# A change to a kernel

A Trainium2 kernel in raw Bass. Each change is traced through the code before it is run; then its result is given, and at the end why.

## The inputs

From the reference program:

~~~python
kernel_name = 'mk_gnn_ffn_d1_gnn_r16_0338d9'
~~~

The reference program's inputs, by name, type and shape:

~~~text
x: float32 [625, 768]
src: int32 [20000]
dst: int32 [20000]
L0_gnn_W1: float32 [768, 1024]
L0_gnn_a_src1: float32 [4, 256]
L0_gnn_a_dst1: float32 [4, 256]
L0_gnn_b1: float32 [1024]
L0_gnn_g1: float32 [1024]
L0_gnn_be1: float32 [1024]
L0_gnn_Wr1: float32 [768, 1024]
L0_gnn_br1: float32 [1024]
L0_gnn_W2: float32 [1024, 768]
L0_gnn_a_src2: float32 [1, 768]
L0_gnn_a_dst2: float32 [1, 768]
L0_gnn_b2: float32 [768]
L0_gnn_g2: float32 [768]
L0_gnn_be2: float32 [768]
L0_gnn_Wr2: float32 [1024, 768]
L0_gnn_br2: float32 [768]
L0_ffn_ln1_g: float32 [768]
L0_ffn_ln1_b: float32 [768]
L0_ffn_ln2_g: float32 [768]
L0_ffn_ln2_b: float32 [768]
L0_ffn_Wq: float32 [12, 768, 64]
L0_ffn_Wk: float32 [12, 768, 64]
L0_ffn_Wv: float32 [12, 768, 64]
L0_ffn_Wp: float32 [768, 768]
L0_ffn_bp: float32 [768]
L0_ffn_Wg: float32 [768, 8]
L0_ffn_W1: float32 [8, 768, 3072]
L0_ffn_b1: float32 [8, 3072]
L0_ffn_W2: float32 [8, 3072, 768]
L0_ffn_b2: float32 [8, 768]
~~~

## The kernel

This version passes the check below. Parts that the changes do not touch are left out, as marked.

~~~python
from contextlib import ExitStack
import concourse.bass as bass
from concourse import mybir
F32, F16, I32, U32 = mybir.dt.float32, mybir.dt.float16, mybir.dt.int32, mybir.dt.uint32
ACT = mybir.ActivationFunctionType
ALU = mybir.AluOpType
AX_X = mybir.AxisListType.X
BIG = 1e30
BANK = 512
SLOT = 2 * BANK
SLOTS = 4
EARLY_RES2 = 2
# ... lines 13 to 16 left out
def item_plan(T, HEADS, FH, FC):
# ... lines 18 to 53 left out
    plan += [(("OT", t), "D") for t in range(T)]
    for t in range(T + 3):
        if t < T:
            plan.append((("proj", t), "D"))
        if 2 <= t < T + 2:
            plan.append((("h2T", t - 2), "A"))
        if t >= 3:
            plan.append((("gate", t - 3), "A"))
    plan += [(("rank",), "D"), (("ids0",), "D"), (("ids",), "D")]
    return plan
def gnn_moe_kernel(nc, x, src, dst, g_W1, g_as1, g_ad1, g_b1, g_g1, g_be1, g_Wr1, g_br1, g_W2, g_as2, g_ad2,
                   g_b2, g_g2, g_be2, g_Wr2, g_br2, ln1_g, ln1_b, ln2_g, ln2_b, Wq, Wk, Wv, Wp, bp, Wg,
                   W1, b1, W2, b2, out):
    N, D = x.shape
    NE = src.shape[0]
    P = 125
    T = N // P
    HEADS, HID = g_as1.shape
    HC = HEADS * HID
    FH, _, HS = Wq.shape
    E, _, DF = W1.shape
    KD, KH = D // 128, HC // 128
# ... lines 76 to 85 left out
    NB = T + E - 1
# ... lines 87 to 96 left out
    with ExitStack() as ctx:
        def sem(name):
            return ctx.enter_context(nc.semaphore(name))
# ... lines 100 to 103 left out
        psum = ctx.enter_context(nc.psum_tensor("psum", [128, SLOTS * SLOT], F32))
        def A(slot, at, n, parts=128):
            return area[0:parts, slot * SW + at:slot * SW + at + n]
        def v3(ap, a):
            return ap.rearrange("p (a b) -> p a b", a=a)
        T_ = low[:, 0:TW]
        X_ = low[0:P, TW:TW + XW]
# ... lines 111 to 113 left out
        h1T = [v3(T_[:, q * KH * (N + 1) // 2:(q + 1) * KH * (N + 1) // 2].bitcast(F16), KH) for q in range(2)]
        tok = v3(X_, T)
# ... lines 116 to 120 left out
        def parts(slot, n):
            return [A(slot, q * n // 2, n // 2).bitcast(F16) for q in range(2)]
# ... lines 123 to 127 left out
        oh_src = A(5, 0, AHEAD_G * J * NP // 2, P).bitcast(F16)
        oh_dst = A(5, AHEAD_G * J * NP // 2, AHEAD_G * J * 64, P).bitcast(F16)
        iota16 = A(2, 3556, 313, P).bitcast(F16)
        zero16 = A(2, 3869, BANK // 2).bitcast(F16)
# ... lines 132 to 139 left out
        distance = A(2, 4125, NP // 2, P).bitcast(F16)
# ... lines 141 to 149 left out
        wq_parts = [T_[:, q * KD * D // 2:(q + 1) * KD * D // 2].bitcast(F16) for q in range(2)]
# ... lines 151 to 153 left out
        OT = [v3(T_[:, q * KD * (N + 1) // 2:(q + 1) * KD * (N + 1) // 2].bitcast(F16), KD) for q in range(2)]
        hT = [v3(A(4, q * KD * (N + 1) // 2, KD * (N + 1) // 2).bitcast(F16), KD) for q in range(2)]
        assert KD * (N + 1) <= KD * D and T == 5
        QW, KW = T * 64, FC * NP // 2
# ... lines 158 to 160 left out
        QT = [[v3(q_places[2 * h + part].bitcast(F16), T) for part in range(2)] for h in range(FH)]
        KT = [v3(A(3, part * KW, KW).bitcast(F16), FC) for part in range(2)]
        Vt = [v3(A(2, part * T * D // 2, T * D // 2, P).bitcast(F16), T) for part in range(2)]
        O = v3(A(0, 0, T * D, P), T)
        causal = A(3, 2 * KW, N, P)
        bp_row = A(3, 2 * KW + N, D, P)
# ... lines 167 to 170 left out
        attT = [[v3(A(4, at + part * T * 64, T * 64, P).bitcast(F16), T) for part in range(2)]
                for at in (0, T * 128)]
        n2 = v3(A(5, 0, T * D, P), T)
        h2T = v3(A(4, 0, KD * N), KD)
        b2_rows = A(2, 4096, D, 64 + E)
        b1_rows = A(3, 2 * KW + N + D + P + QW + 1, CW, 112)
        assert 2 * KW + N + D + P + QW + 1 + CW <= SW and E * C == 48
        W1W, W2W = KD * CW // 2, CK * D // 2
        w1_s = [[v3(A(c, q * W1W, W1W).bitcast(F16), KD) for q in range(2)] for c in range(C)]
        w2_s = [[v3(A(c, 2 * W1W + q * W2W, W2W).bitcast(F16), CK) for q in range(2)] for c in range(C)]
# ... lines 181 to 191 left out
        ht = [v3(carve(D // 2).bitcast(F16), KD) for _ in range(2)]
        hid = [carve(CW) for _ in range(2)]
        hidT = [[v3(carve(CW // 2).bitcast(F16), CK) for _ in range(2)] for _ in range(2)]
# ... lines 195 to 225 left out
        wg_s = small(128, KD, E)
# ... lines 227 to 234 left out
        at2 = [5120]
        def scratch(parts, *shape):
            n = shape[0] * (shape[1] if len(shape) == 2 else 1)
            v = A(2, at2[0], n, parts)
            at2[0] += n
            assert at2[0] <= SW
            return v3(v, shape[0]) if len(shape) == 2 else v
        lg, sel, cum = scratch(P, T, E), scratch(P, T, E), scratch(P, T + 1, E)
        tmx, pos_f = scratch(P, T), scratch(P, T)
        iota8, desc8, zero8, least8 = (scratch(P, E) for _ in range(4))
        nblk, nblk_sum, start, active, active_sum, order, base8, junk8 = (scratch(P, E) for _ in range(8))
# ... lines 246 to 252 stand in the diff
        here16 = v3(scratch(P, T * NB // 2).bitcast(F16), T)
        ids_f = scratch(128, NB)
        id16 = scratch(P, (T + 1) // 2).bitcast(F16)[:, 0:T]
        far, spot0 = scratch(P, T), scratch(P, T)
        row_hot, row_hot0 = (v3(A(2, q * T * 64, T * 64, P).bitcast(F16), T) for q in range(2))
        b2_parts = T_[0:112, 3760:3760 + D // 2].bitcast(F16)
        ids_all = T_[:, 3760 + D // 2:3760 + D // 2 + NB + 3].bitcast(U32)
        ids_now, ids_next, ids_first = (T_[:, 3760 + D // 2 + NB + k:3760 + D // 2 + NB + k + 1].bitcast(U32)
                                        for k in (3, 4, 5))
        assert KD * (N + 1) <= 3760 and 3760 + D // 2 + NB + 6 <= 4400
        b1_parts = T_[0:112, 4400:4400 + CW // 2].bitcast(F16)
        b1_pick = T_[0:112, 4400 + CW // 2:4400 + CW // 2 + E * C // 2].bitcast(F16)
# ... lines 265 to 271 left out
        made = sem("made")
# ... lines 273 to 291 left out
        g_high, g_low = sem("g_high"), sem("g_low")
        w_high, w_low = sem("w_high"), sem("w_low")
        h1_high, hT_high, hT_low, OT_high = sem("h1_high"), sem("hT_high"), sem("hT_low"), sem("OT_high")
        inverted = sem("inverted")
        sc_exp, part_high = sem("sc_exp"), sem("part_high")
        y1_ok, routed, n2_out, total_out = sem("y1_ok"), sem("routed"), sem("n2_out"), sem("total_out")
        raw_in = [sem(f"raw_in{q}") for q in range(RING)]
        high_ok, low_ok = sem("high_ok"), sem("low_ok")
        hthi_ok = sem("hthi_ok")
        turned_ok = sem("turned_ok")
        xt_in, xt_used, xtT, ht_ok = sem("xt_in"), sem("xt_used"), sem("xtT"), sem("ht_ok")
        hid_mm, hid_cp, hid_tr, hid_relu, hid_used = (sem(n) for n in ("hid_mm", "hid_cp", "hid_tr", "hid_relu", "hid_used"))
# ... lines 304 to 312 stand in the diff
        def free(pe, name):
            if item[name] >= SLOTS:
                who, n = emptied[item[name] - SLOTS]
                pe.wait_ge(act_emptied if who == "A" else dve_emptied, n)
        def done(eng, name):
            eng.wait_ge(made, item[name] + 1)
        def was_emptied(eng, name):
            who, n = emptied[item[name]]
            eng.wait_ge(act_emptied if who == "A" else dve_emptied, n)
        def tview(name, k, n, parts=128):
            return v3(place(name, k * 128, parts), k)[:, :, 0:n]
        def bcast(row, parts):
# ... lines 325 to 343 left out
        def expert_blocks(eng, convert, converted, first_tokens, block_steps, block_end):
# ... lines 345 to 349 left out
            with eng.Fori(0, blocks) as b:
                e = eng.value_load(tab[0:1, 0, bass.ds(b, 1)], min_val=0, max_val=E - 1)
                a = eng.value_load(tab[0:1, 1, bass.ds(b, 1)], min_val=0, max_val=E - 1)
# ... lines 353 to 372 left out
        def _(sp):
            sp.dma_start(edge_i[:, 0, :], src.rearrange("(g n) -> g n", g=G)).then_inc(edges_in, 16)
            sp.dma_start(edge_i[:, 1, :], dst.rearrange("(g n) -> g n", g=G)).then_inc(edges_in, 16)
            for t in range(T):
                for r0, r1 in ((0, 112), (112, P)):
                    sp.dma_start(tok[r0:r1, t, :], x[t * P + r0:t * P + r1, :]).then_inc(x_in[t], 16)
# ... lines 379 to 387 left out
            sp.dma_start(wg_s[:, :, :], Wg.rearrange("(k p) e -> p k e", p=128)).then_inc(small_in, 16)
# ... lines 389 to 416 left out
            sp.dma_start(bp_row, bcast(bp, P)).then_inc(late_in, 16)
            for p0 in (0, 64):
                sp.dma_start(b2_rows[p0:p0 + E, :], b2).then_inc(late_in, 16)
            for p0, chunks in ((0, C), (E * C, 2), (64, C)):
                for c in range(chunks):
                    sp.dma_start(b1_rows[p0 + c * E:p0 + (c + 1) * E, :], b1[:, c * CW:(c + 1) * CW]).then_inc(late_in, 16)
# ... lines 423 to 446 left out
            sp.wait_ge(routed, 1)
            blocks = sp.value_load(nblocks[0:1, 0:1], min_val=1, max_val=NB)
            with sp.Fori(0, blocks) as b:
                e = sp.value_load(tab[0:1, 0, bass.ds(b + 1, 1)], min_val=0, max_val=E - 1)
                a = sp.value_load(tab[0:1, 1, bass.ds(b + 1, 1)], min_val=0, max_val=E - 1)
# ... lines 452 to 460 left out
        def _(pool):
            n = [0]
            def link(ins):
                n[0] += 1
                ins.then_inc(pstep, 1)
                pool.wait_ge(pstep, n[0])
# ... lines 467 to 482 left out
            def inverse_root(t0, t1):
                norms[0] += 1
                pool.wait_ge(var_ok, norms[0])
                link(pool.tensor_scalar(rstd[:, t0:t1], mv[:, t0:t1, 1], EPS, None, ALU.add))
# ... lines 487 to 503 left out
            link(pool.tensor_tensor(row2["be2"], row2["be2"], row2["br2"], ALU.add))
            def inverse_root_twice(t):
# ... lines 506 to 508 left out
                link(pool.tensor_scalar(once, var, EPS, None, ALU.add))
# ... lines 510 to 512 left out
                link(pool.tensor_scalar(square, square, EPS, None, ALU.add))
                link(pool.tensor_tensor(square, square, half[:, t:t + 1], ALU.pow))
                pool.tensor_tensor(twice, once, square, ALU.mult).then_inc(rstd_ok, 1)
            def shift_x(t):
                pool.wait_ge(x2_in[t], 32)
                pool.tensor_tensor(total[:, t, :], total[:, t, :], row2["be2"], ALU.add).then_inc(epi_b, 1)
# ... lines 519 to 528 left out
                inverse_root_twice(t)
            pool.wait_ge(w_low, 2)
            link(pool.memset(A(5, 0, 19 * QW), 0.0))
            link(pool.memset(A(4, KD * D, 4 * QW), 0.0))
            pool.memset(q_places[-1], 0.0).then_inc(zeroed, 1)
            pool.wait_ge(w_low, 3)
            link(pool.memset(causal, 0.0))
            link(pool.affine_select(out=causal[:, N - P:N], in_=causal[:, N - P:N], compare_op=ALU.is_ge, fill=-BIG,
                                    base=0, pattern=[[-1, P]], channel_multiplier=1))
            pool.wait_ge(hT_low, T)
            link(pool.memset(ones16, 1.0))
            link(pool.memset(before, 1.0))
# ... lines 541 to 546 stand in the diff
            link(pool.iota(token_id, pattern=[[P, T]], base=-NOWHERE, channel_multiplier=1,
                           allow_small_or_imprecise_dtypes=True))
            link(pool.tensor_copy(id16, token_id))
            link(pool.iota(first_rows, pattern=[[BR, NB + 1]], base=0, channel_multiplier=0,
                           allow_small_or_imprecise_dtypes=True))
            link(pool.iota(iota128, pattern=[[1, 128]], base=0, channel_multiplier=0,
                           allow_small_or_imprecise_dtypes=True))
            link(pool.iota(block_no, pattern=[[1, NB]], base=0, channel_multiplier=0, allow_small_or_imprecise_dtypes=True))
            link(pool.iota(iota8, pattern=[[1, E]], base=0, channel_multiplier=0, allow_small_or_imprecise_dtypes=True))
            pool.iota(desc8, pattern=[[-1, E]], base=E, channel_multiplier=0,
                      allow_small_or_imprecise_dtypes=True).then_inc(consts, 1)
            done(pool, ("KT", FC - 1))
# ... lines 559 to 571 left out
            def fetch_tokens(column, copies):
                pool.tensor_copy(ids_next, column).then_inc(ids_copied, 1)
                pool.wait_ge(ids_copied, copies)
                pool.sem_inc(go, 1)
                pool.indirect_dma_start(xt, None, n2_dram, bass.IndirectOffsetOnAxis(ap=ids_next, axis=0),
                                        bounds_check=N - 1, oob_is_err=False).then_inc(xt_in, 16)
            def fetch_rest(column, copies):
                pool.tensor_copy(ids_now, column).then_inc(ids_copied, 1)
                pool.wait_ge(ids_copied, copies)
                pool.sem_inc(go, 1)
                pool.indirect_dma_start(y_o, None, total_dram, bass.IndirectOffsetOnAxis(ap=ids_now, axis=0),
                                        bounds_check=N - 1, oob_is_err=False).then_inc(rest_in, 16)
            def send_rows():
# ... lines 585 to 591 stand in the diff
            pool.wait_ge(routed, 1)
            blocks = pool.value_load(nblocks[0:1, 0:1], min_val=1, max_val=NB)
            pool.wait_ge(total_out, ROWS_OUT)
            pool.wait_ge(ht_ok, 1)
            fetch_tokens(ids_all[:, 2:3], 1)
            with pool.Fori(0, blocks) as b:
                pool.wait_ge(y_cp, b + 1)
                pool.sem_inc(go, 1)
                send_rows()
                pool.wait_ge(y_out, b * 16 + 16)
                pool.sem_inc(go, 1)
                fetch_rest(ids_all[:, bass.ds(b + 1, 1)], b * 2 + 2)
                pool.wait_ge(ht_ok, b + 2)
                pool.sem_inc(go, 1)
# ... lines 606 to 608 left out
            pool.sem_inc(go, 1)
            send_rows()
            pool.wait_ge(y_out, blocks * 16 + 16)
            pool.sem_inc(go, 1)
            pool.wait_ge(xt_in, blocks * 16 + 32)
            pool.sem_inc(go, 1)
        @block.scalar
        def _(act):
# ... lines 617 to 631 left out
            for d in range(T):
# ... lines 633 to 636 left out
                act.sem_inc(distance_ok[d], 1)
                act.sem_inc(src_act_ready[d], 1)
                with act.Fori(0, groups) as i:
# ... lines 640 to 643 left out
                    act.sem_inc(act_turn, 1)
# ... lines 645 to 647 left out
                copy(("xl1", d), xl1[:, d, :], place(("xl1", d), HC, P))
# ... lines 649 to 656 left out
            def xl2_copy(t):
                done(act, ("xl2", t))
                emptied_by(("xl2", t), act.activation(xl2[:, t, :], place(("xl2", t), D, P), ACT.Copy, scale=1.0 / SCALE_UP))
# ... lines 660 to 665 left out
            for layer, heads in ((1, HEADS), (2, 1)):
# ... lines 667 to 678 left out
                for i in range(n + 2):
# ... lines 680 to 684 left out
                    def source_row(h):
                        copy(("src_row", layer, h), src_row[h % 2], place(("src_row", layer, h), N, P))
                    if i < n:
# ... lines 688 to 690 left out
                        if t == 0:
                            was_emptied(act, ("src_row", layer, h))
# ... lines 693 to 701 left out
                    if layer == 1 and i == 2:
                        copy(("res1", 0), res1_early[0], place(("res1", 0), HC, P))
# ... lines 704 to 706 left out
                    if layer == 1 and i - 2 in RES1_HALVES:
                        t, q = RES1_HALVES[i - 2]
                        copy(("res1", t, q), res1_early[t][:, q * BANK:(q + 1) * BANK], place(("res1", t, q), BANK, P))
                    if layer == 2 and i == 2:
                        for t in range(EARLY_RES2):
                            done(act, ("res2", t))
                            emptied_by(("res2", t), act.activation(res2_early[t], place(("res2", t), D, P), ACT.Copy,
# ... lines 714 to 718 left out
            def V_high(t):
                done(act, ("V", t))
                act.activation(Vt[0][:, t, :], place(("V", t), D, P), ACT.Copy, scale=1.0 / SCALE_UP).then_inc(part_high, 1)
            act.wait_ge(small_in, 80)
            def hT_high_part(t):
# ... lines 724 to 731 left out
                was_emptied(act, ("hT", t))
# ... lines 733 to 742 left out
            for c in range(FC):
# ... lines 744 to 746 left out
                for q, rows in enumerate(HALVES):
                    ins = act.activation(QT[2 * c + q][0][rows, :, 0:P], v3(place(("QT", c), N), T)[rows], ACT.Copy,
                                         scale=1.0 / SCALE_UP)
                ins.then_inc(part_high, 1)
            for c in range(FC):
                done(act, ("KT", c))
                act.activation(KT[0][:, c, 0:N], place(("KT", c), N), ACT.Copy, scale=1.0 / SCALE_UP).then_inc(part_high, 1)
            n = T * FH
            act.wait_ge(zeroed, 2)
            for i in range(n + 3):
# ... lines 757 to 763 left out
                if i < n:
                    was_emptied(act, ("score", i))
                    if i >= 4:
                        was_emptied(act, ("pv", i - 4))
# ... lines 768 to 771 left out
            for t in range(T):
                done(act, ("OT", t))
                act.activation(OT[0][:, :, t * P:(t + 1) * P], tview(("OT", t), KD, P), ACT.Copy).then_inc(OT_high, 1)
            act.wait_ge(late_in, LATE)
            act.activation(b1_parts, b1_rows, ACT.Copy).then_inc(b1_high, 1)
            act.wait_ge(zeroed, 3)
            for p0 in (0, 64):
                ins = act.activation(b2_parts[p0:p0 + E], b2_rows[p0:p0 + E], ACT.Copy)
            ins.then_inc(b2_high, 1)
            def early_high(u):
                act.wait_ge(raw_in[u], 16)
                act.activation(unit_parts(u)[0], raw_view(u), ACT.Copy).then_inc(high_ok, 1)
            for u in (0, 1):
                early_high(u)
            for t in range(T):
                done(act, ("h2T", t))
# ... lines 788 to 793 stand in the diff
            copy(("gate", T - 1), lg[:, T - 1, :], place(("gate", T - 1), E, P))
# ... lines 795 to 804 stand in the diff
            act.sem_inc(hid_cp, 2)
            def high_part(a, b, u):
                w, c, q = UNITS[u]
                if c == C - 1:
                    act.wait_ge(n2_out, ROWS_OUT)
                if c == 2:
                    was_emptied(act, ("ids",))
                act.wait_ge(raw_in[u % RING], a * (U // RING * 16) + (u // RING + 1) * 16)
                act.wait_ge(hid_mm if w == 1 else hid_used, b * C + (c + 1))
                act.activation(unit_parts(u)[0], raw_view(u), ACT.Copy).then_inc(high_ok, 1)
            def tokens_high(b):
                act.wait_ge(turned_ok, b + 1)
# ... lines 817 to 836 left out
        def _(dve):
            n = [0]
            def link(ins):
                n[0] += 1
                ins.then_inc(step, 1)
                dve.wait_ge(step, n[0])
# ... lines 843 to 872 left out
            link(dve.tensor_scalar(mm_s[:, 1:2], mm_s[:, 1:2], float(-P), None, ALU.add))
# ... lines 874 to 877 left out
            dve.sem_inc(bounds_v, 1)
            done(dve, ("edges",))
            dve.tensor_reduce(vm, place(("edges",))[0:2 * T, BANK:BANK + G], AX_X, ALU.max).then_inc(bounds_v, 1)
            emptied_by(("edges",), dve.tensor_copy(
                eT[:, :, :, 0:G], place(("edges",), 2 * J * G, P).rearrange("p (a j g) -> p a j g", a=2, j=J)))
            done(dve, ("bounds",))
            emptied_by(("bounds",), dve.tensor_copy(rr, place(("bounds",), 2 * T, 1)))
            was_emptied(dve, ("bounds",))
            rv = rr.rearrange("p (d a) -> p a d", a=2)
            link(dve.tensor_scalar(rv[:, 1, :], rv[:, 1, :], -1.0, float(G), ALU.mult, ALU.add))
# ... lines 888 to 895 left out
            for t in range(T + 1):
                if t < T:
                    dve.wait_ge(x_in[t], 32)
                    moments(tok, D, t, t + 1)
                if t >= 1:
                    dve.wait_ge(rstd_ok, t)
                    normal(tok[:, t - 1, :], tok[:, t - 1, :], t - 1).then_inc(ln_done["x0"], 1)
# ... lines 903 to 905 left out
            def attention_values(layer, t, heads, width, xl, rows):
                was_emptied(dve, (f"xl{layer}", t))
                for h in range(heads):
                    for q, (row, a, sign) in enumerate(zip(rows, (a_src, a_dst), (1.0, -1.0))):
                        junk = TW + (2 * h + q) * width
                        ins = dve.tensor_tensor_reduce(low[0:P, junk:junk + width], xl[:, t, h * width:(h + 1) * width],
                                                       row[:, h * width:(h + 1) * width], sign, 0.0, ALU.mult,
                                                       ALU.add, a[:, t, h:h + 1])
                link(ins)
            for d in range(T):
# ... lines 916 to 919 left out
                with dve.Fori(0, groups) as i:
                    dve.wait_ge(oh_used[d], i + 1)
                    dve.sem_inc(dve_turn, 1)
                    dve.tensor_tensor(v3(oh_dst[:, bass.ds(i % AHEAD_G * (J * 128), J * 128)], J)[:, :, 0:P], columns,
                                      eT[:, 1, :, bass.ds(lo + i, 1)].broadcast_to([P, J, P]), ALU.is_equal)
                    for j in range(J - 1):
                        ins = dve.tensor_scalar(oh_src[:, bass.ds(i % AHEAD_G * (J * NP) + j * NP, N)], iota16[:, 0:N],
                                                eT[:, 0, j, bass.ds(lo + i, 1)], None, ALU.is_equal)
# ... lines 928 to 932 left out
                emptied_by(("count", d), dve.tensor_copy(counts[:, d, :], place(("count", d), N, P)))
                was_emptied(dve, ("count", d))
                diag = counts[:, d, P * d:P * d + P]
                dve.tensor_tensor(diag, diag, ident[0:P, 0:P], ALU.add).then_inc(counted, 1)
# ... lines 937 to 952 left out
            def graph_attention(layer, heads, width, agg, bias_row, behind=None):
                n_, before_ = heads * T, 0 if layer == 1 else HEADS * T
                source_diagonals(layer, 0)
                for i in range(n_ + 3):
                    g = before_ + i
                    if i < n_:
# ... lines 959 to 963 left out
                        dve.tensor_tensor_reduce(z, z, absent[:, i % T, :], 1.0, 3e38, ALU.add, ALU.min,
# ... lines 965 to 967 left out
                    if 1 <= i <= n_:
                        dve.wait_ge(exp_ok, g)
                        q = slice((g - 1) % 4, (g - 1) % 4 + 1)
                        dve.tensor_scalar(rsum[:, q], rsum[:, q], 1e-16, None, ALU.add).then_inc(sum_ok, 1)
# ... lines 972 to 980 left out
                    if i >= 3:
# ... lines 982 to 985 left out
                        emptied_by(("agg", layer, i - 3), dve.scalar_tensor_tensor(
                            out=agg[:, t, h * width:(h + 1) * width], in0=place(("agg", layer, i - 3), width, P),
                            scalar=rinv[:, q], in1=bias_row[:, h * width:(h + 1) * width], op0=ALU.mult, op1=ALU.add))
                        if behind and h == heads - 1:
                            behind(t)
                was_emptied(dve, ("agg", layer, n_ - 1))
            dve.wait_ge(rows1_in, 64)
            rows_normed = norms[0]
            def shifted1(t):
                dve.wait_ge(rstd_ok, rows_normed + t + 1)
                return dve.scalar_tensor_tensor(out=agg1[:, t, :], in0=agg1[:, t, :], scalar=rstd[:, t:t + 1],
                                                in1=row1["be1"], op0=ALU.mult, op1=ALU.add)
            def behind1(t):
                was_emptied(dve, ("agg", 1, (HEADS - 1) * T + t))
# ... lines 1000 to 1007 left out
            def residual_row(t):
                if t < 3:
                    was_emptied(dve, ("res1", t, 1) if t else ("res1", 0))
                    link(dve.tensor_tensor(res1[:, t, :], res1_early[t], row1["br1"], ALU.add))
                else:
                    done(dve, ("res1", t))
                    emptied_by(("res1", t), dve.tensor_tensor(res1[:, t, :], place(("res1", t), HC, P), row1["br1"], ALU.add))
                    was_emptied(dve, ("res1", t))
            def join_residual(t):
                dve.wait_ge(epi_b, t + 1)
                dve.scalar_tensor_tensor(out=res1[:, t, :], in0=agg1[:, t, :], scalar=0.0, in1=res1[:, t, :],
                                         op0=ALU.max, op1=ALU.add).then_inc(epi_c, 1)
# ... lines 1020 to 1044 left out
            def residual_sum(t):
                dve.wait_ge(epi_b, T + t + 1)
                if t < EARLY_RES2:
                    was_emptied(dve, ("res2", t))
                    link(dve.tensor_tensor(total[:, t, :], res2_early[t], total[:, t, :], ALU.add))
                else:
                    done(dve, ("res2", t))
                    emptied_by(("res2", t), dve.scalar_tensor_tensor(
                        out=total[:, t, :], in0=place(("res2", t), D, P), scalar=1.0 / SCALE_UP, in1=total[:, t, :],
                        op0=ALU.mult, op1=ALU.add))
                    was_emptied(dve, ("res2", t))
                dve.wait_ge(epi_a, T + t + 1)
                dve.wait_ge(rstd_ok, first_norm + t + 1 + (t == T - 1))
                link(dve.scalar_tensor_tensor(out=total[:, t, :], in0=agg2[:, t, :], scalar=rstd[:, t:t + 1],
                                              in1=total[:, t, :], op0=ALU.mult, op1=ALU.add))
                moments(total, D, t, t + 1)
                roots[t] = norms[0]
            def first_norm_twice(t):
# ... lines 1063 to 1067 left out
                normal(tok[:, t, :], total[:, t, :], t)
# ... lines 1069 to 1071 left out
            def behind2(t):
                was_emptied(dve, ("agg", 2, t))
# ... lines 1074 to 1086 left out
            def V_low(t):
                dve.wait_ge(part_high, t + 1)
                emptied_by(("V", t), dve.scalar_tensor_tensor(
                    out=Vt[1][:, t, :], in0=place(("V", t), D, P), scalar=1.0 / SCALE_UP, in1=Vt[0][:, t, :],
# ... lines 1091 to 1106 left out
            for c in range(FC):
# ... lines 1108 to 1110 left out
                for q, rows in enumerate(HALVES):
                    hi_, lo_ = QT[2 * c + q]
                    ins = dve.scalar_tensor_tensor(
                        out=lo_[rows, :, 0:P], in0=v3(place(("QT", c), N), T)[rows], scalar=1.0 / SCALE_UP,
                        in1=hi_[rows, :, 0:P], op0=ALU.mult, op1=ALU.subtract)
                emptied_by(("QT", c), ins)
            for c in range(FC):
                dve.wait_ge(part_high, T + FC + c + 1)
                emptied_by(("KT", c), dve.scalar_tensor_tensor(
                    out=KT[1][:, c, 0:N], in0=place(("KT", c), N), scalar=1.0 / SCALE_UP, in1=KT[0][:, c, 0:N],
# ... lines 1121 to 1124 left out
            for i in range(n_ + 3):
                if i < n_:
# ... lines 1127 to 1130 left out
                    emptied_by(("score", i), dve.tensor_tensor_reduce(
                        abuf[i % ROWS][:, 0:w], place(("score", i), w, P), causal[:, N - w:N], -SCALE, 3e38,
                        ALU.add, ALU.min, negm[:, i % 4:i % 4 + 1]))
# ... lines 1134 to 1145 left out
                if i >= 3:
# ... lines 1147 to 1150 left out
                    emptied_by(("pv", i - 3), dve.tensor_scalar(O[:, t, h * HS:(h + 1) * HS],
                                                                place(("pv", i - 3), HS, P), rinv[:, q], None, ALU.mult))
            for t in range(T):
                columns = slice(t * P, (t + 1) * P)
                dve.wait_ge(OT_high, t + 1)
                emptied_by(("OT", t), dve.tensor_tensor(OT[1][:, :, columns], tview(("OT", t), KD, P),
                                                        OT[0][:, :, columns], ALU.subtract))
            dve.wait_ge(b2_high, 1)
            dve.tensor_tensor(b2_parts[64:64 + E], b2_rows[64:64 + E], b2_parts[64:64 + E], ALU.subtract).then_inc(b1_ok, 1)
            dve.wait_ge(b1_high, 1)
            dve.tensor_tensor(b1_parts[64:112], b1_rows[64:112], b1_parts[64:112], ALU.subtract).then_inc(b1_ok, 1)
            dve.tensor_tensor(b1_pick, ident[0:112, 0:E * C], ident[0:112, 64:112], ALU.add).then_inc(b1_ok, 1)
            dve.sem_inc(low_ok, U)
            def low_part(a, b, u):
                high_, low_ = unit_parts(u)
                dve.wait_ge(high_ok, a * U + (u + 1))
                dve.tensor_tensor(low_, raw_view(u), high_, ALU.subtract).then_inc(low_ok, 1)
# ... lines 1168 to 1180 stand in the diff
            was_emptied(dve, ("gate", T - 1))
            def tokens_low(b):
                dve.wait_ge(hthi_ok, b + 1)
                dve.tensor_tensor(ht[1], turned, ht[0], ALU.subtract).then_inc(ht_ok, 1)
            def by_token(ap, n=E):
                return bass.AP(tensor=ap.tensor, offset=ap.offset, ap=[ap.ap[0], [1, T], [0, n]])
            link(dve.tensor_reduce(tmx, lg, AX_X, ALU.max))
# ... lines 1188 to 1194 stand in the diff
            done(dve, ("rank",))
            emptied_by(("rank",), dve.tensor_copy(cum, v3(place(("rank",), (T + 1) * E, P), T + 1)))
            was_emptied(dve, ("rank",))
            link(dve.tensor_tensor(spot0, cum[:, 0:T, 0], far, ALU.add))
            for t in range(T):
                ins = dve.tensor_scalar(row_hot0[:, t, :], iota128, spot0[:, t:t + 1], None, ALU.is_equal)
            ins.then_inc(spots0_ok, 1)
            number = cum[:, T, :]
            link(dve.tensor_tensor(nblk, number, least8, ALU.is_gt))
            for q in range(1, T):
                link(dve.scalar_tensor_tensor(out=nblk, in0=number, scalar=float(q * BR), in1=nblk,
# ... lines 1206 to 1213 stand in the diff
            link(dve.tensor_tensor(start, nblk_sum, nblk, ALU.subtract))
            link(dve.tensor_tensor(order, active_sum, active, ALU.subtract))
            def over(ap, keep):
                return spread(ap, (1, NB, E), keep)
            link(dve.tensor_tensor(match, over(block_no, 1), over(start, 2), ALU.is_ge))
            link(dve.tensor_tensor(prod, over(block_no, 1), over(nblk_sum, 2), ALU.is_lt))
            link(dve.tensor_tensor(match, match, prod, ALU.mult))
            for q, what in enumerate((iota8, order)):
                link(dve.tensor_tensor(prod, match, over(what, 2), ALU.mult))
                link(dve.tensor_reduce(tab_f[:, q, :], prod, AX_X, ALU.add))
            link(dve.tensor_tensor(prod, over(block_no, 1), over(start, 2), ALU.is_equal))
            link(dve.tensor_tensor(prod, prod, match, ALU.mult))
            link(dve.tensor_reduce(tab_f[:, 2, :], prod, AX_X, ALU.add))
# ... lines 1227 to 1229 left out
            dve.tensor_copy(nblocks, nblk_sum[0:1, E - 1:E]).then_inc(routed, 1)
            dve.sem_inc(hid_relu, 2)
            link(dve.tensor_scalar(base8, start, float(BR), None, ALU.mult))
            link(dve.tensor_tensor(cum[:, 0:T, :], cum[:, 0:T, :], spread(base8, (P, T, E), 2), ALU.add))
            link(dve.tensor_tensor(sel, sel, cum[:, 0:T, :], ALU.mult))
            link(dve.tensor_reduce(pos_f, sel, AX_X, ALU.add))
            link(dve.tensor_tensor(reached, by_token(pos_f, NB + 1), spread(first_rows, (P, T, NB + 1), 2), ALU.is_ge))
            link(dve.tensor_reduce(block_of, reached[:, :, 1:NB + 1], AX_X, ALU.add))
            link(dve.scalar_tensor_tensor(out=row_in, in0=block_of, scalar=float(-BR), in1=pos_f, op0=ALU.mult, op1=ALU.add))
            for t in range(T):
                dve.tensor_scalar(row_hot[:, t, :], iota128, row_in[:, t:t + 1], None, ALU.is_equal)
            link(dve.tensor_tensor(here, reached[:, :, 0:NB], reached[:, :, 1:NB + 1], ALU.subtract))
            dve.tensor_tensor(here16, here, by_token(token_id, NB), ALU.mult).then_inc(spots_ok, 1)
            done(dve, ("ids",))
# ... lines 1244 to 1257 stand in the diff
                if 1 <= s_ <= C:
                    c = s_ - 1
                    dve.wait_ge(hidhi_ok, b * C + (c + 1))
                    dve.tensor_tensor(hidT[c % 2][1], v3(psum[:, (2 + c % 2) * BANK:(3 + c % 2) * BANK], CK),
                                      hidT[c % 2][0], ALU.subtract).then_inc(hid_relu, 1)
                    if c == C - 1:
                        tokens_low(b + 1)
            def block_end(b):
                dve.wait_ge(hid_used, b * C + 2 * C)
                dve.wait_ge(rest_in, b * 16 + 16)
                dve.tensor_tensor(v3(y_o, 2), v3(psum[:, 4 * BANK:6 * BANK], 2)[:, :, 0:D // 2], v3(y_o, 2),
                                  ALU.add).then_inc(y_cp, 1)
            dve.sem_inc(y_cp, 1)
            expert_blocks(dve, low_part, 2, None, block_steps, block_end)
        @block.tensor
        def _(pe):
            def turn(name, k, tile):
                free(pe, name)
                w = tile.shape[-1] // k
                parts = tile.shape[0]
                for q in range(k):
                    ins = pe.transpose(place(name)[0:w, q * 128:q * 128 + parts], tile[:, q * w:(q + 1) * w],
                                       ident[0:parts, 0:parts])
                ins.then_inc(made, 1)
            def product(name, k, left, right, width, parts, first=0, whole=True):
                if first == 0:
                    free(pe, name)
                at = first
                while at < width:
                    w = min(BANK, width - at)
                    for q in range(k):
                        ins = pe.matmul(place(name)[0:parts, at:at + w], left(q), right(q)[:, at:at + w],
                                        start=(q == 0), stop=(q == k - 1))
                    at += w
                if whole:
                    ins.then_inc(made, 1)
            pe.wait_ge(bounds_v, 1)
            out_e = place(("edges",))
# ... lines 1296 to 1299 left out
            pe.transpose(out_e[0:2 * T, BANK:BANK + G], v_b, ident[0:G, 0:G]).then_inc(made, 1)
            pe.wait_ge(bounds_v, 2)
            pe.transpose(place(("bounds",))[0:1, 0:2 * T], vm, ident[0:2 * T, 0:2 * T]).then_inc(made, 1)
            for t in range(T):
                pe.wait_ge(ln_done["x0"], t + 1)
                turn(("x0T", t), KD, tok[:, t, :])
            pe.wait_ge(w1g_in, 16)
            pe.wait_ge(bounds_r, 1)
            for d in range(T):
                pe.sem_inc(oh_used[d], AHEAD_G)
                was_emptied(pe, ("x0T", d))
                product(("xl1", d), KD, lambda k: aT6[:, k, d * P:(d + 1) * P], lambda k: w1_g[:, k, :], HC, P)
                groups = pe.value_load(ri[0:1, 2 * d:2 * d + 1], min_val=1, max_val=G)
                free(pe, ("count", d))
                low_, high = place(("count", d))[0:P, 0:BANK], place(("count", d))[0:P, BANK:N]
# ... lines 1315 to 1326 left out
                pe.matmul(high, zero16[:, 0:P], zero16[:, 0:N - BANK], start=False, stop=True).then_inc(made, 1)
            def by_x0_half(t, q):
                product(("res1", t, q), KD, lambda k: aT6[:, k, t * P:(t + 1) * P],
                        lambda k: wr1_g[:, k, q * BANK:(q + 1) * BANK], BANK, P)
            def graph_attention(layer, heads, width, xl, behind=None):
                n_, before_ = heads * T, 0 if layer == 1 else HEADS * T
                for i in range(n_ + 2):
                    if i == 0 or (i % T == T - 2 and i // T + 1 < heads):
                        name = ("src_row", layer, (i + 2) // T)
                        free(pe, name)
                        pe.wait_ge(row_ok, (i + 2) // T + 1 + (HEADS if layer == 2 else 0))
                        for c0, c1 in [(t * P, (t + 1) * P) for t in range(T - 1)] + [(N - P, BANK), (BANK, N)]:
                            ins = pe.matmul(place(name)[0:P, c0:c1], ones[0:P, 0:P],
                                            low[0:P, TW + XW + CWD + c0:TW + XW + CWD + c1], start=True, stop=True)
                        ins.then_inc(made, 1)
# ... lines 1342 to 1346 left out
                    if i >= 2:
                        h = (i - 2) // T
                        was_emptied(pe, ("probT", layer, i - 2))
                        product(("agg", layer, i - 2), T, lambda k: probT[i % 2][:, k, :],
# ... lines 1351 to 1353 left out
            def by_x0(t, first=0, width=HC, whole=True):
                product(("res1", t), KD, lambda k: aT6[:, k, t * P:(t + 1) * P], lambda k: wr1_g[:, k, :], width, P,
# ... lines 1356 to 1362 left out
            def by_h1(name, t, high_low, first=0, width=D, whole=True):
                product((name, t), 3 * KH, lambda k: h1T[PARTS[k % 3][0]][:, k // 3, t * P:(t + 1) * P],
                        lambda k: v3(high_low[PARTS[k % 3][1]], KH)[:, k // 3, :], width, P, first, whole)
            def by_high_first(name, t, left, high_low, depth):
                free(pe, name)
                out_ = place(name)
                for x_ in range(2):
                    if x_:
                        was_emptied(pe, ("h1T", t))
# ... lines 1372 to 1378 left out
                ins.then_inc(made, 1)
            for t in range(T + 1):
# ... lines 1381 to 1386 left out
                if t >= 2:
                    was_emptied(pe, ("h1T", t - 1))
# ... lines 1389 to 1396 left out
            for name, t in NORM_ORDER:
# ... lines 1398 to 1402 left out
                if name == "V":
                    pe.wait_ge(w_low, 1)
                    pe.wait_ge(hT_low, t + 1)
                    product(("V", t), 3 * KD, lambda k: hT[PARTS[k % 3][0]][:, k // 3, t * P:(t + 1) * P],
                            lambda k: v3(wv_parts[PARTS[k % 3][1]], KD)[:, k // 3, :], D, P)
            def turned_product(name, c, high_low):
                product((name, c), 3 * KD,
# ... lines 1410 to 1417 left out
            was_emptied(pe, ("QT", FC - 1))
            was_emptied(pe, ("KT", FC - 1))
            n_ = T * FH
            def turn_scores(name, k, tile):
                free(pe, name)
                for q in range(k):
                    w = 128 if q < k - 1 else P
                    ins = pe.transpose(place(name)[0:w, q * 128:q * 128 + P], tile[:, q * P:q * P + w], ident[0:P, 0:P])
                ins.then_inc(made, 1)
            for i in range(n_ + 3):
                if i < n_:
                    t, h = divmod(i, FH)
                    product(("score", i), 3, lambda k: QT[h][PARTS[k][0]][:, t, :],
                            lambda k: KT[PARTS[k][1]][:, h // 2, :], (t + 1) * P, 128)
                if 2 <= i < n_ + 2:
                    t = (i - 2) // FH
                    pe.wait_ge(sc_exp, i - 1)
                    turn_scores(("attT", i - 2), t + 1, abuf[(i - 2) % ROWS])
                if i >= 3:
                    t, h = divmod(i - 3, FH)
                    if i == 3:
                        was_emptied(pe, ("V", T - 1))
                    was_emptied(pe, ("attT", i - 3))
                    product(("pv", i - 3), 3 * (t + 1), lambda k: attT[(i - 3) % 2][PARTS[k % 3][0]][:, k // 3, :],
                            lambda k: Vt[PARTS[k % 3][1]][:, k // 3, h * HS:(h + 1) * HS], HS, 128)
            was_emptied(pe, ("pv", n_ - 1))
# ... lines 1444 to 1468 stand in the diff
            for t in range(T):
                ins = pe.matmul(place(("ids0",), 1), row_hot0[:, t, :], id16[:, t:t + 1], start=(t == 0), stop=(t == T - 1))
            ins.then_inc(made, 1)
            def turn_tokens(b):
                pe.wait_ge(xt_in, b * 16 + 16)
                for k in range(KD):
                    ins = pe.transpose(psum[:, 6 * BANK + k * BR:6 * BANK + (k + 1) * BR],
                                       xt[:, k * 128:(k + 1) * 128], ident)
                ins.then_inc(xt_used, 1)
            turn_tokens(0)
            free(pe, ("ids",))
            pe.wait_ge(spots_ok, 1)
            for t in range(T):
                ins = pe.matmul(place(("ids",), NB), row_hot[:, t, :], here16[:, t, :], start=(t == 0), stop=(t == T - 1))
            ins.then_inc(made, 1)
            pe.wait_ge(routed, 1)
            blocks = pe.value_load(nblocks[0:1, 0:1], min_val=1, max_val=NB)
            pe.sem_inc(hid_tr, 2)
            pe.sem_inc(hid_mm, C)
            pe.sem_inc(hid_used, C)
            pe.wait_ge(b1_ok, 3)
            with pe.Fori(0, blocks) as b:
                e = pe.value_load(tab[0:1, 0, bass.ds(b, 1)], min_val=0, max_val=E - 1)
                a = pe.value_load(tab[0:1, 1, bass.ds(b, 1)], min_val=0, max_val=E - 1)
                def first_product(c):
# ... lines 1494 to 1497 left out
                    pe.matmul(psum[:, (c % 2) * BANK:(c % 2 + 1) * BANK],
                              b1_pick[:, bass.ds(e + c * E, 1)].broadcast_to([112, BR]), b1_parts, start=True, stop=False)
# ... lines 1500 to 1563 left out
~~~

## The check

Each version is built for the chip and then run in the instruction-level simulator with its race detector on. The run must end, and the outputs must be finite and agree with the reference within bounds. A version can fail by a data race, a semaphore race, a deadlock, NaN or inf, wrong values, a read of memory that it has not written, or a refusal by the build. The simulator fills memory that was never written with NaN and refuses most reads of bytes that still belong to an earlier tile. The race detector takes semaphore waits and drains, with what follows from them, as order. Queue order serves between TensorE's matmuls and transposes, except in the row-tile case below; on another engine it does not order a compute instruction's write after an earlier compute instruction's read, whatever the distance. It also counts as data races, when nothing orders them, two engines on one PSUM bank and 32-partition quadrant, reads included; two matmuls from different row tiles of one tiling mode into one bank and quadrant; and two Pool instructions in which different Q7 cores both read or both write the same 16 partitions, the cores being counted from each operand's start partition. A wait on an engine's compute instruction covers its earlier compute instructions. Most reads of SBUF or PSUM bytes last written under another tensor's name are refused, padding included.

## Change 1, to the kernel above

~~~diff
--- before.py
+++ after.py
@@ -246,7 +246,7 @@
         block_no, match, prod, tab_f = scratch(1, NB), scratch(1, NB, E), scratch(1, NB, E), scratch(1, 4, NB)
         before = A(3, 2 * KW + N + D, PP // 2, P).bitcast(F16)[:, 0:P]
         ones16 = scratch(P, PP // 2).bitcast(F16)[:, 0:P]
-        sel16 = v3(scratch(P, T * E // 2).bitcast(F16), T)
+        sel16 = v3(scratch(P, (T + 1) * E // 2).bitcast(F16), T + 1)
         reached, here = scratch(P, T, NB + 1), scratch(P, T, NB)
         first_rows, row_in, block_of = scratch(P, NB + 1), scratch(P, T), scratch(P, T)
         iota128 = scratch(P, 64).bitcast(F16)
@@ -304,9 +304,9 @@
         hidhi_ok = sem("hidhi_ok")
         y_cp, y_out, rest_in = sem("y_cp"), sem("y_out"), sem("rest_in")
         go = sem("go")
-        spots0_ok, ids0_ok = sem("spots0_ok"), sem("ids0_ok")
+        spots0_ok, turned_half = sem("spots0_ok"), sem("turned_half")
         spots_ok, ids_ok, ids_copied = sem("spots_ok"), sem("ids_ok"), sem("ids_copied")
-        sel_ok = sem("sel_ok")
+        sel_ok, h2T_part = sem("sel_ok"), sem("h2T_part")
         def place(name, n=SLOT, parts=128):
             s = item[name] % SLOTS
             return psum[0:parts, s * SLOT:s * SLOT + n]
@@ -541,6 +541,7 @@
             link(pool.affine_select(out=before, in_=before, compare_op=ALU.is_gt, fill=0.0,
                                     base=0, pattern=[[1, P]], channel_multiplier=-1))
             link(pool.memset(zero8, 0.0))
+            link(pool.memset(sel16[:, T, :], 0.0))
             link(pool.memset(least8, 0.0))
             link(pool.memset(least8[:, 0:1], -1.0))
             link(pool.memset(tab, 0))
@@ -585,7 +586,7 @@
                 pool.indirect_dma_start(out, bass.IndirectOffsetOnAxis(ap=ids_now, axis=0), y_o, None,
                                         bounds_check=N - 1, oob_is_err=False).then_inc(y_out, 16)
             pool.wait_ge(n2_out, ROWS_OUT)
-            pool.wait_ge(ids0_ok, 1)
+            was_emptied(pool, ("ids0",))
             pool.indirect_dma_start(xt, None, n2_dram, bass.IndirectOffsetOnAxis(ap=ids_first, axis=0),
                                     bounds_check=N - 1, oob_is_err=False).then_inc(xt_in, 16)
             pool.wait_ge(ids_ok, 1)
@@ -788,6 +789,8 @@
                 for k in range(KD):
                     ins = act.activation(h2T[:, k, t * P:(t + 1) * P], tview(("h2T", t), KD, P)[:, k, :],
                                          ACT.Identity, scale=cols[:, 2, k:k + 1], bias=cols[:, 3, k:k + 1])
+                    if k < KD - 1:
+                        ins.then_inc(h2T_part, 1)
                 emptied_by(("h2T", t), ins)
                 if t >= 1:
                     copy(("gate", t - 1), lg[:, t - 1, :], place(("gate", t - 1), E, P))
@@ -795,10 +798,11 @@
             for u in range(2, EARLY):
                 early_high(u)
             act.wait_ge(xt_used, 1)
-            for k in range(KD):
+            for k in range(4):
                 ins = act.activation(turned[:, k, :], psum[:, 6 * BANK + k * BR:6 * BANK + (k + 1) * BR],
                                      ACT.Identity, scale=cols[:, 2, k:k + 1], bias=cols[:, 3, k:k + 1])
-            ins.then_inc(turned_ok, 1)
+            ins.then_inc(turned_half, 1)
+            act.wait_ge(turned_half, 1)
             act.wait_ge(turned_ok, 1)
             act.activation(ht[0], turned, ACT.Copy).then_inc(hthi_ok, 1)
             act.wait_ge(routed, 1)
@@ -1168,13 +1172,16 @@
             for u in (0, 1):
                 low_part(0, 0, u)
             dve.wait_ge(late_in, LATE)
+            for t in range(T - 2, T):
+                link(dve.tensor_tensor(tok[:, t, :], tok[:, t, :], bp_row, ALU.add))
             for t in range(T):
                 done(dve, ("proj", t))
                 emptied_by(("proj", t), dve.scalar_tensor_tensor(
                     out=tok[:, t, :], in0=place(("proj", t), D, P), scalar=1.0 / SCALE_UP, in1=tok[:, t, :],
                     op0=ALU.mult, op1=ALU.add))
                 was_emptied(dve, ("proj", t))
-                link(dve.tensor_tensor(tok[:, t, :], tok[:, t, :], bp_row, ALU.add))
+                if t < T - 2:
+                    link(dve.tensor_tensor(tok[:, t, :], tok[:, t, :], bp_row, ALU.add))
                 variance(tok, D, t, t + 1)
                 normal(n2[:, t, :], tok[:, t, :], t).then_inc(ln_done["n2"], 1)
                 dve.tensor_tensor(total[:, t, :], total[:, t, :], tok[:, t, :], ALU.add).then_inc(summed, 1)
@@ -1188,7 +1195,7 @@
             link(dve.tensor_tensor(sel, lg, by_token(tmx), ALU.is_equal))
             link(dve.tensor_tensor(sel, sel, spread(desc8, (P, T, E), 2), ALU.mult))
             link(dve.tensor_reduce(tmx, sel, AX_X, ALU.max))
-            dve.tensor_tensor(sel16, sel, by_token(tmx), ALU.is_equal).then_inc(sel_ok, 1)
+            dve.tensor_tensor(sel16[:, 0:T, :], sel, by_token(tmx), ALU.is_equal).then_inc(sel_ok, 1)
             dve.tensor_tensor(sel, sel, by_token(tmx), ALU.is_equal).then_inc(sel_ok, 1)
             dve.wait_ge(sel_ok, 2)
             link(dve.tensor_scalar(far, sel[:, :, 0], -2.0 * NOWHERE, 2.0 * NOWHERE, ALU.mult, ALU.add))
@@ -1206,8 +1213,6 @@
                                               op0=ALU.is_gt, op1=ALU.add))
             done(dve, ("ids0",))
             emptied_by(("ids0",), dve.tensor_scalar(ids_first, place(("ids0",), 1), float(NOWHERE), None, ALU.add))
-            was_emptied(dve, ("ids0",))
-            dve.sem_inc(ids0_ok, 1)
             link(dve.tensor_scalar(active, nblk, 0.0, None, ALU.is_gt))
             link(dve.tensor_tensor_scan(nblk_sum, nblk, zero8, 0.0, ALU.add, ALU.add))
             link(dve.tensor_tensor_scan(active_sum, active, zero8, 0.0, ALU.add, ALU.add))
@@ -1244,14 +1249,15 @@
             emptied_by(("ids",), dve.tensor_scalar(ids_f, place(("ids",), NB), float(NOWHERE), None, ALU.add))
             was_emptied(dve, ("ids",))
             dve.tensor_copy(ids_all[:, 1:NB + 1], ids_f).then_inc(ids_ok, 1)
-            tokens_low(0)
-            dve.wait_ge(routed, 1)
-            def turn_in(b):
+            def turn_in(b, k0=0):
                 dve.wait_ge(xt_used, b + 1)
-                for k in range(KD):
+                for k in range(k0, KD):
                     ins = dve.tensor_scalar(turned[:, k, :], psum[:, 6 * BANK + k * BR:6 * BANK + (k + 1) * BR],
                                             cols[:, 2, k:k + 1], cols[:, 3, k:k + 1], ALU.mult, ALU.add)
                 ins.then_inc(turned_ok, 1)
+            turn_in(0, 4)
+            tokens_low(0)
+            dve.wait_ge(routed, 1)
             def block_steps(b, e, s_):
                 if s_ == 3:
                     turn_in(b + 1)
@@ -1444,25 +1450,32 @@
             for t in range(T):
                 turn(("OT", t), KD, O[:, t, :])
             pe.wait_ge(weights_split, 2)
-            was_emptied(pe, ("OT", T - 1))
             pe.wait_ge(small_in, 80)
             for t in range(T + 3):
                 if t < T:
+                    was_emptied(pe, ("OT", t))
                     product(("proj", t), 3 * KD, lambda k: OT[PARTS[k % 3][0]][:, k // 3, t * P:(t + 1) * P],
                             lambda k: v3(wp_parts[PARTS[k % 3][1]], KD)[:, k // 3, :], D, P)
                 if 2 <= t < T + 2:
                     pe.wait_ge(ln_done["n2"], t - 1)
                     turn(("h2T", t - 2), KD, n2[:, t - 2, :])
                 if t >= 3:
-                    was_emptied(pe, ("h2T", t - 3))
-                    product(("gate", t - 3), KD, lambda k: h2T[:, k, (t - 3) * P:(t - 2) * P], lambda k: wg_s[:, k, :], E, P)
+                    free(pe, ("gate", t - 3))
+                    for k in range(KD):
+                        if k < KD - 1:
+                            pe.wait_ge(h2T_part, (t - 3) * (KD - 1) + k + 1)
+                        else:
+                            was_emptied(pe, ("h2T", t - 3))
+                        ins = pe.matmul(place(("gate", t - 3), E, P), h2T[:, k, (t - 3) * P:(t - 2) * P], wg_s[:, k, :],
+                                        start=(k == 0), stop=(k == KD - 1))
+                    ins.then_inc(made, 1)
             pe.wait_ge(sel_ok, 1)
             free(pe, ("rank",))
-            for t in range(T + 1):
-                for q in range(min(t + 1, T)):
-                    ins = pe.matmul(place(("rank",))[0:P, t * E:(t + 1) * E],
-                                    before if q == t else ones16, sel16[:, q, :],
-                                    start=(q == 0), stop=(q == min(t, T - 1)))
+            rank_out, picks = place(("rank",), (T + 1) * E, P), sel16.rearrange("p t e -> p (t e)")
+            pe.matmul(rank_out, before, picks, start=True, stop=False)
+            for far_ in range(1, T + 1):
+                ins = pe.matmul(rank_out[:, far_ * E:(T + 1) * E], ones16, picks[:, 0:(T + 1 - far_) * E], start=False,
+                                stop=(far_ == T))
             ins.then_inc(made, 1)
             free(pe, ("ids0",))
             pe.wait_ge(spots0_ok, 1)
~~~

### Trace

1. The hunks in order:
 - `sel16` grows from T to T+1 blocks of E fp16.
 - Semaphore `ids0_ok` goes; `turned_half` and `h2T_part` come.
 - Pool gains `memset(sel16[:, T, :], 0.0)`.
 - Pool's wait on `ids0_ok` becomes `was_emptied(pool, ("ids0",))`.
 - ACT increments `h2T_part` for each k below KD-1.
 - ACT turns only k = 0..3 of block 0 into `turned` and waits on `turned_half`.
 - DVE adds `bp_row` to `tok` for the last two t before the proj loop.
 - DVE writes `sel16[:, 0:T, :]`.
 - DVE drops its wait and increment after `ids0`.
 - DVE runs `turn_in(0, 4)` before `tokens_low(0)`.
 - PE waits per t on OT, per k on h2T, and forms `rank` with six matmuls.

2. Sizes. T = 5 and P = 125 give N = 625. `b1_pick` takes columns 64:112, so E*C = 48; with `iota8`, E = 8, C = 6 and NB = 12. The bound `KD * (N + 1) <= 3760` fits KD = 6, D = 768. `hidT` takes one bank as CK blocks of 128, so CK = 4 and CW = 512.

3. Does the larger `sel16` still fit? It goes from 20 to 24 words. `w1_s` and `w2_s` fill 4 × 1536 = 6144 words of a slot, so SW is at least 6144. The visible scratch from 5120 comes to about 840 words, ending near 5960. Growth of 4 words is small against that margin.

4. Is the zero block written before PE reads it? Pool's memset is linked and sits in the chain that ends in `.then_inc(consts, 1)`, beside `ones16`, `before`, `zero8` and `desc8`. The `consts` wait is unprinted. PE reads `before` and `ones16` from that same chain, and the memset is an earlier linked member, so whatever orders those reads against `consts` covers this one. DVE writes only blocks 0..4, which are disjoint. `link` separates the memset from its Pool neighbours.

5. Is the rank sum the same? The first matmul gives block t the value before·sel[t] for t = 0..4, and before·0 for t = 5, with start over all 48 columns.
 - far_ = 1: blocks 1..5 add ones·sel[0..4].
 - far_ = 3: blocks 3..5 add sel[0..2].
 - far_ = 5: block 5 adds sel[0], width 8 on both sides.
 Block 2 ends as before·sel[2] + ones·(sel[1] + sel[0]); block 5 as ones over all five. The old loop for t = 5 used `ones16` for q = 0..4, which is equal. The first matmul sets the written-bits of all 48 columns, so later ones add. The stop flag is on a narrower matmul; the Trainium skill's PSUM page says the last flag acts as none. The merge `p t e -> p (t e)` is contiguous, 48 fp16. Both operands are fp16 on 125 partitions. Sums are exact small integers.

6. Gate, per k. ACT increments `h2T_part` for k = 0..4, five per t. PE waits for (t-3)*5 + k + 1: for the first tile 1..5, for the middle one 11..15, for the last 21..25. k = 5 waits on the emptying by the last activation. Each wait names precisely the activation that wrote that k, since only ACT increments, in order. `free` precedes the first write. Gate and h2T are neighbouring items in the plan, so PE's gate slot and the slot ACT still reads differ and share no bank. The group opens at k = 0 and no other PE write comes between.

7. Proj, per t. `was_emptied(pe, ("OT", t))` waits for DVE's write of `OT[1]` columns t. That instruction came after `dve.wait_ge(OT_high, t + 1)`, so ACT's `OT[0]` is covered too. PE reads columns t*125..t*125+124 while DVE may write the next 125; the bytes are disjoint. PSUM: proj 0 lies four items after OT 1, and `product` calls `free`, which waits for OT 1 to be emptied; proj 1 likewise waits on OT 2, proj 2 on OT 3, and h2T 0 on OT 4. The removed wait therefore leaves no slot open.

8. Bias. `bp_row` is loaded under `late_in`, and DVE has waited for LATE. Could `tok` for t = 3, 4 still be unwritten, or still read by PE? DVE itself wrote it by `normal`; PE read `tok` only for the x0T transposes, and DVE has since consumed OT products that rest on its own later writes of `O`. Both additions are linked, so the proj instruction reads settled bytes. For t = 3, 4 the following `variance` comes after `was_emptied(dve, ("proj", t))`. Only rounding order changes.

9. `ids0`. The plan marks it "D", and `emptied` serves ACT and Pool lookups ahead of the DVE code, as `was_emptied(act, ("score", i))` shows. Pool then waits on the instruction that writes `ids_first`, so its gather is ordered. DVE loses a wait; does its next instruction need it? `active` reads `nblk`, whose last write is linked. Nothing printed on DVE reads `ids_first`. Closed.

10. `turned`, block 0. BR = 128, so k = 0..3 fill bank 6 (4 × 128 = 512) and k = 4, 5 lie in bank 7. ACT reads only bank 6 and DVE only bank 7, so simultaneous reads do not collide. Both wait for `xt_used` 1, on PE's last transpose. DVE's operands are one PSUM tensor and two pointer scalars from `cols`, a form the loop already uses; ACT read `cols` in the h2T step, before PE's gate products and hence before `xt_used`.

11. ACT waits `turned_half` 1 (its own four pieces) and `turned_ok` 1 (DVE's two), then writes `ht[0]` and raises `hthi_ok`. DVE's `tokens_low(0)` waits for `hthi_ok` 1, which implies both halves, then reads `turned` and `ht[0]`. `turned_ok` is now raised only by DVE: 1 here, b+2 at `turn_in(b + 1)`, matching `tokens_high(b)`'s b+1. The next overwrite of banks 6 and 7 needs a new `xt_in`, fetched by Pool only after `ht_ok` 1. That closes reuse.

12. Could it deadlock? ACT now blocks until DVE passes `ids`. DVE reaches there after PE's `ids` matmul, which needs `spots_ok` (DVE, earlier), `xt_in` (Pool, after `n2_out` and the `ids0` emptying) and earlier emptyings. None of these is raised by ACT after its new wait. `free(pe, ("ids",))` looks back four items, to one emptied before this point. DVE's `routed` increment precedes `ids`. No cycle.

13. Does DVE's earlier write of `turned` meet an older tenant? Its carve is unprinted. DVE has waited for `xt_used`, which follows PE's earlier reads and the `n2_out` gating of the gather, and it has waited for the last gate emptying on ACT. No printed reader remains.

14. No fault was found. The riskiest access is DVE and ACT sharing `turned` and PSUM slot 3, closed by the bank split at k = 4 and by `act.wait_ge(turned_ok, 1)` before `hthi_ok`. Residual doubt rests on unprinted carves and on the narrow stop in `rank`. The forecast is a pass.

Verdict before the run: it passes the check (chance of passing: 82 in 100).

### Result

The version passed the check. It also gave the right result on a Trainium2 chip.

## Why change 1 passed

A near version failed with a data race:

~~~text
PsumBankConflict: PSUM bank conflict (core 0): DVE READ(psum) and the earlier Activation READ(psum) both use PSUM bank 6, partitions 0-31, and nothing orders them: the earlier instruction is Activation instruction #436 and engine DVE is only synchronized with Activation instructions through #429.
Prior Instruction I-1903 : ACT Activation out=[dt.float32@low_set+256:[[15813, 128], [1, 128]]] in=[dt.float32@psum_set+3328:[[4096, 128], [1, 128]], dt.float32@smalls_set+409:[[528, 128], [1, 1]], dt.float32@smalls_set+403:[[528, 128], [1, 1]], 0] func=ActivationFunctionType.Identity  update:S[turned_half]++1
[cut]
~~~

From that version to this one:

~~~diff
--- before.py
+++ after.py
@@ -799,5 +799,5 @@
                 early_high(u)
             act.wait_ge(xt_used, 1)
-            for k in range(KD // 2):
+            for k in range(4):
                 ins = act.activation(turned[:, k, :], psum[:, 6 * BANK + k * BR:6 * BANK + (k + 1) * BR],
                                      ACT.Identity, scale=cols[:, 2, k:k + 1], bias=cols[:, 3, k:k + 1])
@@ -1256,5 +1256,5 @@
                                             cols[:, 2, k:k + 1], cols[:, 3, k:k + 1], ALU.mult, ALU.add)
                 ins.then_inc(turned_ok, 1)
-            turn_in(0, KD // 2)
+            turn_in(0, 4)
             tokens_low(0)
             dve.wait_ge(routed, 1)
~~~

It could most easily have broken where block 0's tokens are now turned by two engines at once. Both ACT and DVE start after `xt_used` 1, and nothing orders one engine's reads against the other's. The passing code splits at four: ACT runs `for k in range(4)` and DVE runs `turn_in(0, 4)`.

Each piece is 128 columns and a bank holds 512. So k = 0..3 are exactly bank 6, and k = 4, 5 lie in bank 7.

The near version split at `KD // 2`. The message names ACT's input at `psum_set+3328`. That is 6 × 512 + 256, so k = 2, and it carries `turned_half`, so it is ACT's last piece. DVE therefore began at k = 3, columns 384 to 511 of bank 6. The message reports the pair: a DVE read and an ACT read, bank 6, partitions 0-31, unordered.

The rule, that two engines may not meet in one bank and quadrant, reads included, is the checker's. The Trainium skill's PSUM page reports the same for ScalarE and VectorE reads on trn2. The near version on a chip: not run.

The data join is also closed: ACT waits for `turned_half` 1 and `turned_ok` 1 before it writes `ht[0]`, and `tokens_low(0)` waits for the resulting `hthi_ok`.

The trace in hindsight. The forecast was right. Step 10 decided it: "ACT reads only bank 6 and DVE only bank 7", which the near version's message confirms from the other side.

Step 6 is false where it argues from "Gate and h2T are neighbouring items". The h2T tile with the same index, which ACT may still be reading, lies two to four items before its gate: three for gates 0, 2 and 3, four for gate 1, two for gate 4. With four slots gate 1 takes the very slot of h2T 1; there `free(pe, ("gate", t - 3))` closes it, because it waits for that h2T tile to be emptied. For the other gates the slots differ.

Step 9's early use of `emptied` on Pool, step 4's `consts` wait and step 13's place of `turned` rested on left-out lines. The pass settles these for the simulator, along with the space sum of step 3 and the narrow stop of step 5. The separate chip run gave the right result.

To carry over. When a loop over PSUM pieces is split between two engines that run unordered, convert the split index to bank numbers: here four pieces of 128 columns fill a bank, so a split at three leaves both engines reading bank 6.
